# A change to a kernel

A Trainium2 kernel in raw Bass. Each change is traced through the code before it is run; then its result is given, and at the end why.

## The inputs

From the reference program:

~~~python
kernel_name = 'mk_conv_seq_d2_conv_nhwc768_r2_0c302d'
_drawn_inputs = setup_inputs
def setup_inputs(seed: int=0):
    np.random.seed(seed)
    _w = jnp.asarray
    def _rec_inputs():
        import jax
        import jax.numpy as jnp
        _gk = jax.random.key(seed)
        x = -2.692e-05 + 0.9999 * jax.random.normal(jax.random.fold_in(_gk, 1), (4, 45, 90, 384), jnp.float32)
        return x
    x = _rec_inputs()
    def _L0_conv_setup():
        import jax, jax.numpy as jnp
        import numpy as np
        NUM_BLOCKS = 8
        BLOCK = 48
        FACTOR = 1
        LAM = 0.01
        FRAC = 1.0
        SCALE = 0.02
        def _softshrink(v, lam):
            return jnp.where(v > lam, v - lam, jnp.where(v < -lam, v + lam, 0.0))
        key = jax.random.key(seed)
        k1, k2, k3, k4, k5 = jax.random.split(key, 5)
        B, H, W, C = (4, 45, 90, 384)
        x = jax.random.normal(k1, (B, H, W, C), jnp.float32)
        w1 = SCALE * jax.random.normal(k2, (2, NUM_BLOCKS, BLOCK, BLOCK * FACTOR), jnp.float32)
        b1 = SCALE * jax.random.normal(k3, (2, NUM_BLOCKS, BLOCK * FACTOR), jnp.float32)
        w2 = SCALE * jax.random.normal(k4, (2, NUM_BLOCKS, BLOCK * FACTOR, BLOCK), jnp.float32)
        b2 = SCALE * jax.random.normal(k5, (2, NUM_BLOCKS, BLOCK), jnp.float32)
        return {'x': x, 'w1': w1, 'b1': b1, 'w2': w2, 'b2': b2}
    _L0_conv_all = _L0_conv_setup()
    _L0_conv_in = {k: v for k, v in _L0_conv_all.items() if k in ('w1', 'b1', 'w2', 'b2')}
    del _L0_conv_all
    def _L1_conv_setup():
        import jax, jax.numpy as jnp
        import numpy as np
        NUM_BLOCKS = 8
        SPARSITY = 0.01
        HARD_FRAC = 1.0
        HSF = 1
        SCALE = 0.02
        def _softshrink(v, lam):
            return jnp.sign(v) * jnp.maximum(jnp.abs(v) - lam, 0.0)
        key = jax.random.key(seed)
        ks = jax.random.split(key, 5)
        B, H, W, C = (4, 45, 90, 384)
        nb, bs = (NUM_BLOCKS, C // NUM_BLOCKS)
        x = jax.random.normal(ks[0], (B, H, W, C), jnp.float32)
        w1 = SCALE * jax.random.normal(ks[1], (2, nb, bs, bs * HSF), jnp.float32)
        b1 = SCALE * jax.random.normal(ks[2], (2, nb, bs * HSF), jnp.float32)
        w2 = SCALE * jax.random.normal(ks[3], (2, nb, bs * HSF, bs), jnp.float32)
        b2 = SCALE * jax.random.normal(ks[4], (2, nb, bs), jnp.float32)
        return {'x': x, 'w1': w1, 'b1': b1, 'w2': w2, 'b2': b2}
    _L1_conv_all = _L1_conv_setup()
    _L1_conv_in = {k: v for k, v in _L1_conv_all.items() if k in ('w1', 'b1', 'w2', 'b2')}
    del _L1_conv_all
    return {'x': x, 'L0_conv_w1': _L0_conv_in['w1'], 'L0_conv_b1': _L0_conv_in['b1'], 'L0_conv_w2': _L0_conv_in['w2'], 'L0_conv_b2': _L0_conv_in['b2'], 'L1_conv_w1': _L1_conv_in['w1'], 'L1_conv_b1': _L1_conv_in['b1'], 'L1_conv_w2': _L1_conv_in['w2'], 'L1_conv_b2': _L1_conv_in['b2']}
def setup_inputs(seed=0):
    import zlib
    import numpy as np
    out = dict(_drawn_inputs(seed))
    spreads = {}
    factors = {'L0_conv_w1': 8.0,
     'L0_conv_b1': 8.0,
     'L0_conv_w2': 8.0,
     'L0_conv_b2': 8.0,
     'L1_conv_w1': 4.64,
     'L1_conv_b1': 8.0,
     'L1_conv_w2': 3.845,
     'L1_conv_b2': 3.753}
    for name, (base, spread) in spreads.items():
        noise = np.random.default_rng([zlib.crc32(name.encode()), seed]).standard_normal(out[name].shape)
        drawn = base * np.exp(spread * noise) if base else spread * noise
        out[name] = jnp.asarray(drawn.astype(out[name].dtype))
    for name, factor in factors.items():
        out[name] = (out[name] * factor).astype(out[name].dtype)
    return out
~~~

## The kernel

This version passes the check below.

~~~python
from contextlib import ExitStack
import numpy as np
import concourse.bass as bass
from concourse import mybir
F32 = mybir.dt.float32
ALU = mybir.AluOpType
ACT = mybir.ActivationFunctionType
B, H, W, C = 4, 45, 90, 384
KW, KWP = 23, 24
BS, NBLK = 48, 8
LAM = 0.01
HALVES = 2
HC = C // HALVES
TASKS = B * HALVES
STEP = 4
STEPS = -(-KW // STEP)
NSTEPS = TASKS * STEPS
GROUPS = -(-H // 4)
XCH = 8
NXC = -(-H // XCH)
IMGS, FS, BT, JR = 3, 4, 3, 3
JSETS = [(0, 3), (3, 6), (6, 9), (9, 11), (11, 12)]
KH = [0] + [k for j in range(1, H // 2 + 1) for k in (j, H - j)]
def constants():
    norm = 1 / np.sqrt(H * W)
    w, kw, h, kh = np.arange(W), np.arange(KWP), np.arange(H), np.array(KH)
    parts = {}
    def put(name, rows, *at):
        full = np.zeros((128, rows.shape[1]))
        for a in at or (0,):
            full[a:a + rows.shape[0]] = rows
        parts[name] = full
    aw = 2 * np.pi * (np.outer(w, kw) % W) / W
    live = kw < KW
    put("w_fwd", np.concatenate([np.cos(aw) * live, -np.sin(aw) * live], 1))
    ah = 2 * np.pi * (np.outer(h, kh) % H) / H
    co, si = np.cos(ah) * norm, np.sin(ah) * norm
    put("h_fwd", np.stack([np.concatenate([co, -si], 1), np.concatenate([si, co], 1)], 1).reshape(2 * H, 2 * H))
    put("h_inv_re", -np.concatenate([co.T, si.T], 1), 0, 64)
    put("h_inv_im", -np.concatenate([-si.T, co.T], 1), 0, 64)
    weight = np.where(kw == 0, 1.0, 2.0)[:KW, None]
    ai = aw.T[:KW]
    put("w_inv", np.stack([np.cos(ai) * weight, -np.sin(ai) * weight], 1).reshape(2 * KW, W), 0, 64)
    put("ident", np.eye(128))
    sign = np.ones((128, 1))
    sign[BS:2 * BS] = -1
    put("sign", sign)
    lam = np.zeros((128, 1))
    lam[[BS, 64 + BS]] = LAM
    put("lam", lam)
    at, where = 0, {}
    for name, a in parts.items():
        where[name] = (at, a.shape[1])
        at += a.shape[1]
    return np.concatenate(list(parts.values()), 1).astype(np.float32), where
def kws(g):
    return min(STEP, KW - STEP * (g % STEPS))
def schedule():
    order = [("fwd", 0, g) for g in range(GROUPS)] + [("x", 1, None)]
    order += [("load", 0), ("load", 1), ("a", 0)]
    fillers = [[] for _ in range(NSTEPS + 1)]
    for s in range(NSTEPS):
        t, i = divmod(s, STEPS)
        if i < 3 and t + 1 < TASKS:
            fillers[s] = [("fwd", t + 1, 4 * i + k) for k in range(4)]
        if i >= 3 and t > 0:
            fillers[s] = [("inv", t - 1, 4 * (i - 3) + k) for k in range(4)]
    for s in range(NSTEPS + 1):
        t, i = divmod(s, STEPS)
        fill = list(fillers[s])
        if s + 2 < NSTEPS:
            order.append(("load", s + 2))
        if i == 2 and 0 < t < TASKS:
            order += [("rows", t - 1, j) for j in range(JR)]
        if s > 0:
            order.append(("c1", s - 1))
        order += fill[0:1]
        if s < NSTEPS:
            order.append(("c0", s))
        if s > 0:
            order.append(("d1", s - 1))
        order += fill[1:2]
        if s < NSTEPS:
            order.append(("d0", s))
        if s + 1 < NSTEPS:
            order.append(("a", s + 1))
        if s > 0:
            order.append(("t", s - 1))
        order += fill[2:3]
        if s > 0:
            order.append(("e", s - 1))
        order += fill[3:4]
    order += [("rows", TASKS - 1, j) for j in range(JR)]
    order += [("inv", TASKS - 1, g) for g in range(GROUPS)]
    return order
def spectral_layers(nc, x, l0_w1, l0_b1, l0_w2, l0_b2, l1_w1, l1_b1, l1_w2, l1_b2, const, out, where):
    ctx = ExitStack()
    with ctx:
        sb = lambda name, shape: ctx.enter_context(nc.sbuf_tensor(name, shape, F32))
        sem = lambda name: ctx.enter_context(nc.semaphore(name))
        scr_f = [nc.dram_tensor(f"scr_f{t}", (H, 2, KWP, HC), F32, kind="Internal").ap() for t in range(TASKS)]
        scr_i = [nc.dram_tensor(f"scr_i{t}", (KWP, 2, H, HC), F32, kind="Internal").ap() for t in range(TASKS)]
        img = [sb(f"img{k}", [128, H, HC]) for k in range(IMGS)]
        cst = sb("cst", [128, const.shape[1]])
        K = {n: cst[:, a:a + m] for n, (a, m) in where.items()}
        w10 = sb("w10", [128, 2, HALVES, 2, 64])
        w20 = sb("w20", [128, HALVES, 2, 64])
        w1 = sb("w1", [128, 2, HALVES * 2, 2 * BS + 1])
        w21 = sb("w21", [128, NBLK, 2 * BS])
        bias0 = sb("bias0", [128, HALVES, 2])
        bias1 = sb("bias1", [128, NBLK])
        fs = [sb(f"fs{k}", [128, 2 * HC]) for k in range(FS)]
        bt = [sb(f"bt{k}", [128, STEP * HC + 16]) for k in range(BT)]
        xs = [sb(f"xs{k}", [128, 2, STEP, 2 * H]) for k in range(2)]
        o10 = sb("o10", [128, 2, STEP * H])
        p0 = sb("p0", [128, 2, STEP * H])
        ev = sb("ev", [128, 2, H])
        nt = [sb(f"nt{k}", [128, 2, STEP, 64]) for k in range(2)]
        o11 = sb("o11", [128, 4, STEP, 64])
        p1 = sb("p1", [128, 2, 2 * HC])
        ns = sb("ns", [128, 2, 4, 2, BS])
        et = [sb(f"et{k}", [128, STEP, HC]) for k in range(2)]
        jr = [sb(f"jr{k}", [128, 3, 2 * HC]) for k in range(JR)]
        ps = ctx.enter_context(nc.psum_tensor("ps", [128, 8, 512], F32))
        P0, P1, P2, P3 = 0, 2, 4, 6
        c_ld = sem("const_loaded")
        w_clr = [sem("l0_weights_cleared"), sem("l1_weights_cleared")]
        w_ld = [sem("l0_weights_loaded"), sem("l1_weights_loaded")]
        w_ok = sem("weights_ready")
        pads = sem("pads_cleared")
        x_ld = [[sem(f"x{k}_{c}_loaded") for c in range(NXC)] for k in range(IMGS)]
        x_first = [[sem(f"x{k}_{c}_first_loaded") for c in range(NXC)] for k in range(2)]
        y_st = [[sem(f"y{k}_{c}_stored") for c in range(NXC)] for k in range(IMGS)]
        f_mm, f_cp = sem("fwd_product"), sem("fwd_copied")
        f_st = [sem(f"f{k}_stored") for k in range(FS)]
        b_ld = [sem(f"b{k}_loaded") for k in range(BT)]
        a_mm, a_act, a_dve = sem("a_product"), sem("a_copied_act"), sem("a_copied_dve")
        c0_mm, c0_act, c0_dve = sem("c0_product"), sem("c0_relu_act"), sem("c0_relu_dve")
        d0_mm, d0_p, d0_ss, d0_ev, d0_sym, re_ok = (sem("d0_product"), sem("d0_clipped"), sem("d0_shrunk"), sem("d0_kw0_shrunk"),
                                                  sem("d0_kw0_even"), sem("re_added"))
        c1_mm, c1_act, c1_dve = sem("c1_product"), sem("c1_relu_act"), sem("c1_relu_dve")
        d1_mm, d1_p, d1_ss = sem("d1_product"), sem("d1_clipped"), sem("d1_shrunk")
        t_mm, t_add = sem("t_product"), sem("t_added")
        e_mm, e_act, e_dve = sem("e_product"), sem("e_copied_act"), sem("e_copied_dve")
        e_st = [sem(f"e{k}_stored") for k in range(2)]
        j_ld = [sem(f"j{k}_loaded") for k in range(JR)]
        i_mm, i_add = sem("inv_product"), sem("inv_added")
        order = schedule()
        NT = NSTEPS
        jset = {g: j for j, (a, b) in enumerate(JSETS) for g in range(a, b)}
        def bank_of(t, j):
            n = t * len(JSETS) + j
            return n % JR, n // JR
        def set_dmas(j):
            return 1 if JSETS[j][0] == GROUPS - 1 else 2
        def rows_landed(t, j):
            k, _ = bank_of(t, j)
            n = t * len(JSETS) + j
            return sum(16 * set_dmas(m % len(JSETS)) for m in range(k, n + 1, JR))
        def f_dmas(g):
            return 1 if g == GROUPS - 1 else 2
        def f_stored(t, g):
            n = t * GROUPS + g
            return sum(16 * f_dmas(m % GROUPS) for m in range(n % FS, n + 1, FS))
        def hrows(g):
            return 4 * g, min(4 * g + 4, H)
        def x_loaded(t, c):
            k, used = t % IMGS, t // IMGS
            if k < 2:
                return (x_ld[k][c], 16 * used) if used else (x_first[k][c], 16)
            return x_ld[k][c], 16 * (used + 1)
        def block_no(t, n):
            return 4 * (t % HALVES) + n
        block = ctx.enter_context(nc.Block())
        @block.sync
        def _(sp):
            sp.dma_start(cst[:, :], const).then_inc(c_ld, 16)
            for c in range(NXC):
                r0, r1 = c * XCH, min(c * XCH + XCH, H)
                sp.dma_start(img[0][0:W, r0:r1, :], x[0, r0:r1, :, 0:HC].rearrange("h w c -> w h c")).then_inc(x_first[0][c], 16)
            for kind, *what in order:
                if kind == "fwd":
                    t, g = what
                    n, (h0, h1) = t * GROUPS + g, hrows(g)
                    k = n % FS
                    sp.wait_ge(f_cp, n + 1)
                    for r in range(f_dmas(g)):
                        a, b = h0 + 2 * r, min(h0 + 2 * r + 2, h1)
                        sp.dma_start(scr_f[t][a:b].rearrange("h e k c -> (e k) h c"),
                                     fs[k][64 * r:64 * r + 2 * KWP, 0:(b - a) * HC].rearrange("q (h c) -> q h c", c=HC)).then_inc(f_st[k], 16)
                if kind == "load":
                    s, = what
                    t, i = divmod(s, STEPS)
                    if i == 0:
                        for g in range(GROUPS - FS, GROUPS):
                            sp.wait_ge(f_st[(t * GROUPS + g) % FS], f_stored(t, g))
                    if s >= BT:
                        sp.wait_ge(a_mm, 2 * (s - BT + 1))
                    rows = scr_f[t].rearrange("h e k c -> (h e) k c")[:, STEP * i:STEP * i + kws(s), :]
                    sp.dma_start(bt[s % BT][0:2 * H, 0:kws(s) * HC].rearrange("p (k c) -> p k c", c=HC), rows).then_inc(b_ld[s % BT], 16)
                if kind == "e":
                    s, = what
                    t, i = divmod(s, STEPS)
                    sp.wait_ge(e_act, s + 1)
                    sp.wait_ge(e_dve, s + 1)
                    sp.dma_start(scr_i[t][STEP * i:STEP * i + STEP].rearrange("k e h c -> (e h) k c"),
                                 et[s % 2][0:2 * H, :, :]).then_inc(e_st[s % 2], 16)
                if kind == "rows" or (kind == "inv" and what[1] in (2, 5)):
                    t, j = what if kind == "rows" else (what[0], jset[what[1]] + JR)
                    k, used = bank_of(t, j)
                    if j == 0:
                        for e in range(2):
                            sp.wait_ge(e_st[(t * STEPS + STEPS - 1 - e) % 2], 16 * ((t * STEPS + STEPS - 1 - e) // 2 + 1))
                    if used:
                        m = t * len(JSETS) + j - JR
                        sp.wait_ge(i_mm, m // len(JSETS) * GROUPS + JSETS[m % len(JSETS)][1])
                    g0, g1 = JSETS[j]
                    rows = scr_i[t].rearrange("k e h c -> (k e) h c")
                    if g0 == GROUPS - 1:
                        sp.dma_start(jr[k][0:2 * KWP, 0, 0:HC], rows[:, 4 * g0, :]).then_inc(j_ld[k], 16)
                    else:
                        four = rows[:, 4 * g0:4 * g1, :].rearrange("q (g r s) c -> q g r (s c)", r=2, s=2)
                        for r in range(2):
                            sp.dma_start(jr[k][64 * r:64 * r + 2 * KWP, 0:g1 - g0, :], four[:, :, r, :]).then_inc(j_ld[k], 16)
        @block.gpsimd
        def _(pool):
            nc.gpsimd.memset(w10[:], 0.0).then_inc(w_clr[0], 1)
            nc.gpsimd.memset(w20[:], 0.0).then_inc(w_clr[0], 1)
            nc.gpsimd.memset(bias0[:], 1.0).then_inc(w_clr[0], 1)
            pool.wait_ge(w_clr[0], 3)
            for ab in range(2):
                pool.dma_start(w10[64 * ab:64 * ab + BS, 0, :, :, 0:BS].rearrange("i f q o -> i (f q) o"),
                               l0_w1[0, ab::2].rearrange("n i o -> i n o")).then_inc(w_ld[0], 16)
            for q in range(2):
                for f in range(HALVES):
                    n = 4 * f + 2 * q
                    pool.dma_start(w20[64 * q:64 * q + BS, f, :, 0:BS], l0_w2[0, n:n + 2].rearrange("n i o -> i n o")).then_inc(w_ld[0], 16)
                    pool.dma_start(w20[64 * q + BS:64 * q + BS + 1, f, :, 0:BS], l0_b2[0:1, n:n + 2]).then_inc(w_ld[0], 16)
                    pool.dma_start(bias0[64 * q:64 * q + BS, f, :], l0_b1[0, n:n + 2].rearrange("n o -> o n"), allow_slow_non_contiguous=True).then_inc(w_ld[0], 16)
            for c in range(NXC):
                r0, r1 = c * XCH, min(c * XCH + XCH, H)
                pool.wait_ge(x_first[1][c], 16)
                pool.dma_start(img[2][0:W, r0:r1, :], x[1, r0:r1, :, 0:HC].rearrange("h w c -> w h c")).then_inc(x_ld[2][c], 16)
            def refill(t, c):
                k, t1 = t % IMGS, t + IMGS
                if t1 < TASKS:
                    r0, r1 = c * XCH, min(c * XCH + XCH, H)
                    b, f = divmod(t1, HALVES)
                    pool.wait_ge(y_st[k][c], 16 * (t // IMGS + 1))
                    pool.dma_start(img[k][0:W, r0:r1, :], x[b, r0:r1, :, f * HC:(f + 1) * HC].rearrange("h w c -> w h c")).then_inc(x_ld[k][c], 16)
            for kind, *what in order:
                if kind == "d0":
                    s, = what
                    pool.wait_ge(a_act, s + 1)
                    pool.wait_ge(a_dve, s + 1)
                    pool.wait_ge(d0_ss, 2 * s + 2)
                    pool.wait_ge(d0_sym, 2 * (s // STEPS + 1))
                    re = xs[s % 2][:, :, 0:kws(s), 0:H]
                    nc.gpsimd.tensor_tensor(re, re, nt[s % 2][:, :, 0:kws(s), 0:H], ALU.subtract).then_inc(re_ok, 1)
                if kind == "inv" and (what[1] % 2 == 1 or what[1] == GROUPS - 1):
                    t, g = what
                    c, k, (b, f) = g // 2, t % IMGS, divmod(t, HALVES)
                    r0, r1 = c * XCH, min(c * XCH + XCH, H)
                    pool.wait_ge(i_add, t * GROUPS + g + 1)
                    pool.dma_start(out[b, r0:r1, :, f * HC:(f + 1) * HC].rearrange("h w c -> w h c"), img[k][0:W, r0:r1, :]).then_inc(y_st[k][c], 16)
                    if c > 0:
                        refill(t, c - 1)
                if kind == "load" and what[0] % STEPS == 2 and what[0] // STEPS >= 2:
                    refill(what[0] // STEPS - 2, NXC - 1)
            for t in range(TASKS - IMGS, TASKS):
                for c in range(NXC):
                    pool.wait_ge(y_st[t % IMGS][c], 16 * (t // IMGS + 1))
        @block.scalar
        def _(act):
            act.wait_ge(w_clr[1], 3)
            for ab in range(2):
                for src in range(2):
                    for o in range(2):
                        act.dma_start(w1[64 * ab:64 * ab + BS, src, :, o * BS:(o + 1) * BS],
                                      l1_w1[src ^ o, ab::2].rearrange("n i o -> i n o")).then_inc(w_ld[1], 16)
            for i in range(2):
                for o in range(2):
                    act.dma_start(w21[i * BS:(i + 1) * BS, :, o * BS:(o + 1) * BS], l1_w2[i ^ o].rearrange("n i o -> i n o")).then_inc(w_ld[1], 16)
            for o in range(2):
                act.dma_start(w21[2 * BS:2 * BS + 1, :, o * BS:(o + 1) * BS], l1_b2[o:o + 1]).then_inc(w_ld[1], 16)
                act.dma_start(bias1[o * BS:(o + 1) * BS, :], l1_b1[o].rearrange("n o -> o n"), allow_slow_non_contiguous=True).then_inc(w_ld[1], 16)
            for kind, *what in order:
                if kind == "fwd":
                    t, g = what
                    n, (h0, h1) = t * GROUPS + g, hrows(g)
                    k, rows, cols = n % FS, (112, 2 * KWP)[g == GROUPS - 1], min(2, h1 - h0) * HC
                    if n >= FS:
                        act.wait_ge(f_st[k], f_stored((n - FS) // GROUPS, (n - FS) % GROUPS))
                    act.wait_ge(f_mm, n + 1)
                    nc.scalar.activation(fs[k][0:rows, 0:cols], ps[0:rows, P3 + g % 2, 0:cols], ACT.Copy).then_inc(f_cp, 1)
                if kind == "x":
                    for c in range(NXC):
                        r0, r1 = c * XCH, min(c * XCH + XCH, H)
                        act.dma_start(img[1][0:W, r0:r1, :], x[0, r0:r1, :, HC:2 * HC].rearrange("h w c -> w h c")).then_inc(x_first[1][c], 16)
                if kind == "a":
                    s, = what
                    act.wait_ge(a_mm, 2 * s + 1)
                    nc.scalar.activation(xs[s % 2][:, 0, 0:kws(s), :], ps[:, P0, 0:kws(s) * 2 * H].rearrange("p (k m) -> p k m", m=2 * H), ACT.Copy).then_inc(a_act, 1)
                if kind == "c0":
                    s, = what
                    if s == 0:
                        act.wait_ge(w_ok, 5)
                    act.wait_ge(c0_mm, s + 1)
                    nc.scalar.activation(o10[:, 0, 0:kws(s) * H], ps[:, P1, 0:kws(s) * H], ACT.Relu,
                                         bias=bias0[:, s // STEPS % HALVES, 0:1]).then_inc(c0_act, 1)
                if kind == "d0":
                    s, = what
                    act.wait_ge(d0_mm, s + 1)
                    nc.scalar.activation(p0[:, :, 0:kws(s) * H], ps[:, P1:P1 + 2, 0:kws(s) * H], ACT.Relu).then_inc(d0_p, 1)
                if kind == "c1":
                    s, = what
                    n = kws(s) * H
                    for q in range(2):
                        b = block_no(s // STEPS, 2 * q)
                        act.wait_ge(c1_mm, 2 * s + 2)
                        nc.scalar.activation(o11[0:2 * BS + 1, 2 * q, 0:kws(s), 0:H],
                                             ps[0:2 * BS + 1, P2, q * STEP * H:q * STEP * H + n].rearrange("p (k m) -> p k m", m=H), ACT.Relu, bias=bias1[0:2 * BS + 1, b:b + 1]).then_inc(c1_act, 1)
                if kind == "d1":
                    s, = what
                    for p in range(2):
                        rows = 64 + H if 2 * p + 2 <= kws(s) else H
                        act.wait_ge(d1_mm, 2 * s + p + 1)
                        nc.scalar.activation(p1[0:rows, p, :], ps[0:rows, P2 + p, 0:2 * HC], ACT.Relu).then_inc(d1_p, 1)
                if kind == "e":
                    s, = what
                    if s >= 2:
                        act.wait_ge(e_st[s % 2], 16 * (s // 2))
                    act.wait_ge(e_mm, s + 1)
                    nc.scalar.activation(et[s % 2][0:2 * H, 0::2, :], ps[0:2 * H, P0, 0:2 * HC].rearrange("p (k c) -> p k c", c=HC), ACT.Copy).then_inc(e_act, 1)
        @block.vector
        def _(dve):
            nc.vector.memset(w1[:], 0.0).then_inc(w_clr[1], 1)
            nc.vector.memset(w21[:], 0.0).then_inc(w_clr[1], 1)
            nc.vector.memset(bias1[:], 1.0).then_inc(w_clr[1], 1)
            nc.vector.memset(ps[:, P3:P3 + 2, :], 0.0).then_inc(pads, 1)
            for t in bt:
                nc.vector.memset(t[:, STEP * HC:], 0.0).then_inc(pads, 1)
            for t in (o11, *nt):
                nc.vector.memset(t[:], 0.0).then_inc(pads, 1)
            dve.wait_ge(c_ld, 16)
            dve.wait_ge(w_ld[0], 16 * 14)
            nc.vector.tensor_scalar(w10[:, 1], w10[:, 0], -1.0, None, ALU.mult).then_inc(w_ok, 1)
            v = w20[:, :, :, 0:BS].rearrange("p f n o -> p (f n) o")
            nc.vector.tensor_scalar(v, v, K["lam"], 0.5, ALU.add, ALU.mult).then_inc(w_ok, 1)
            dve.wait_ge(w_ld[1], 16 * 16)
            v = w1[0:112, 1, :, 0:BS]
            nc.vector.tensor_scalar(v, v, -1.0, None, ALU.mult).then_inc(w_ok, 1)
            v = w21[0:2 * BS, :, 0:BS]
            nc.vector.tensor_scalar(v, v, K["sign"][0:2 * BS, :], None, ALU.mult).then_inc(w_ok, 1)
            v = w21[2 * BS:2 * BS + 1, :, :]
            nc.vector.tensor_scalar(v, v, LAM, None, ALU.add).then_inc(w_ok, 1)
            dve.wait_ge(w_ok, 5)
            for kind, *what in order:
                if kind == "a":
                    s, = what
                    dve.wait_ge(a_mm, 2 * s + 2)
                    nc.vector.tensor_copy(xs[s % 2][:, 1, 0:kws(s), :], ps[:, P0 + 1, 0:kws(s) * 2 * H].rearrange("p (k m) -> p k m", m=2 * H)).then_inc(a_dve, 1)
                if kind == "c0":
                    s, = what
                    dve.wait_ge(c0_mm, s + 1)
                    nc.vector.tensor_scalar(o10[:, 1, 0:kws(s) * H], ps[:, P1 + 1, 0:kws(s) * H],
                                            bias0[:, s // STEPS % HALVES, 1:2], 0.0, ALU.add, ALU.max).then_inc(c0_dve, 1)
                if kind == "d0":
                    s, = what
                    n, t0, even = kws(s), nt[s % 2], s % STEPS == 0
                    dve.wait_ge(d0_p, s + 1)
                    for q in range(2):
                        if even:
                            nc.vector.scalar_tensor_tensor(out=ev[:, q, :], in0=p0[:, q, 0:H], scalar=LAM, in1=ps[:, P1 + q, 0:H],
                                                           op0=ALU.min, op1=ALU.subtract).then_inc(d0_ev, 1)
                        k0 = int(even)
                        nc.vector.scalar_tensor_tensor(out=t0[:, q, k0:n, 0:H], in0=p0[:, q, k0 * H:n * H].rearrange("p (k m) -> p k m", m=H), scalar=LAM,
                                                       in1=ps[:, P1 + q, k0 * H:n * H].rearrange("p (k m) -> p k m", m=H),
                                                       op0=ALU.min, op1=ALU.subtract).then_inc(d0_ss, 1)
                    if even:
                        dve.wait_ge(d0_ev, 2 * (s // STEPS + 1))
                        one, two = (ev[:, :, k:H:2].unsqueeze(3).to_broadcast([128, 2, H // 2, 2]) for k in (1, 2))
                        nc.vector.tensor_tensor(t0[:, :, 0, 1:H].rearrange("p q (j r) -> p q j r", r=2), one, two, ALU.add).then_inc(d0_sym, 1)
                        nc.vector.tensor_tensor(t0[:, :, 0, 0:1], ev[:, :, 0:1], ev[:, :, 0:1], ALU.add).then_inc(d0_sym, 1)
                if kind == "c1":
                    s, = what
                    n = kws(s) * H
                    for q in range(2):
                        b = block_no(s // STEPS, 2 * q + 1)
                        dve.wait_ge(c1_mm, 2 * s + 2)
                        nc.vector.tensor_scalar(o11[0:2 * BS + 1, 2 * q + 1, 0:kws(s), 0:H],
                                                ps[0:2 * BS + 1, P2 + 1, q * STEP * H:q * STEP * H + n].rearrange("p (k m) -> p k m", m=H),
                                                bias1[0:2 * BS + 1, b:b + 1], 0.0, ALU.add, ALU.max).then_inc(c1_dve, 1)
                if kind == "d1":
                    s, = what
                    for p in range(2):
                        rows = 64 + H if 2 * p + 2 <= kws(s) else H
                        dve.wait_ge(d1_p, 2 * s + p + 1)
                        nc.vector.scalar_tensor_tensor(out=ns[0:rows, p].rearrange("p n r c -> p (n r c)"), in0=p1[0:rows, p, :], scalar=2 * LAM,
                                                       in1=ps[0:rows, P2 + p, 0:2 * HC], op0=ALU.min, op1=ALU.subtract).then_inc(d1_ss, 1)
                if kind == "t":
                    s, = what
                    dve.wait_ge(t_mm, s + 1)
                    for p in range(2):
                        rows = 64 + H if 2 * p + 2 <= kws(s) else H
                        v = ns[0:rows, p, :, 0, :]
                        nc.vector.tensor_tensor(v, ps[0:rows, P2 + p, 0:256].rearrange("p (n c) -> p n c", c=64)[:, :, 0:BS], v, ALU.add).then_inc(t_add, 1)
                if kind == "e":
                    s, = what
                    n = kws(s) // 2
                    if s >= 2:
                        dve.wait_ge(e_st[s % 2], 16 * (s // 2))
                    dve.wait_ge(e_mm, s + 1)
                    nc.vector.tensor_copy(et[s % 2][0:2 * H, 1:2 * n:2, :], ps[0:2 * H, P0 + 1, 0:n * HC].rearrange("p (k c) -> p k c", c=HC)).then_inc(e_dve, 1)
                if kind == "inv":
                    t, g = what
                    h0, h1 = hrows(g)
                    dve.wait_ge(i_mm, t * GROUPS + g + 1)
                    y = img[t % IMGS][0:W, h0:h1, :]
                    if h1 - h0 == 4:
                        y, p = y.rearrange("p (r s) c -> p r (s c)", r=2), ps[0:W, P3:P3 + 2, 0:2 * HC]
                    else:
                        y, p = y.rearrange("p h c -> p (h c)"), ps[0:W, P3, 0:HC]
                    nc.vector.tensor_tensor(y, p, y, ALU.add).then_inc(i_add, 1)
        @block.tensor
        def _(pe):
            mm = nc.tensor.matmul
            pe.wait_ge(c_ld, 16)
            pe.wait_ge(pads, 1)
            tenant = [[], []]
            def vacate(bank):
                for sem_, n in tenant[bank]:
                    pe.wait_ge(sem_, n)
            for kind, *what in order:
                if kind == "fwd":
                    t, g = what
                    h0, h1 = hrows(g)
                    if g % 2 == 0:
                        pe.wait_ge(*x_loaded(t, g // 2))
                    vacate(g % 2)
                    for r in range(f_dmas(g)):
                        a, b = h0 + 2 * r, min(h0 + 2 * r + 2, h1)
                        last = mm(ps[64 * r:64 * r + 2 * KWP, P3 + g % 2, 0:(b - a) * HC], K["w_fwd"][0:W, :],
                                  img[t % IMGS][0:W, a:b, :].rearrange("p h c -> p (h c)"), start=True, stop=True)
                    last.then_inc(f_mm, 1)
                    tenant[g % 2] = [(f_cp, t * GROUPS + g + 1)]
                if kind == "inv":
                    t, g = what
                    j = jset[g]
                    k, _ = bank_of(t, j)
                    if g == JSETS[j][0]:
                        pe.wait_ge(j_ld[k], rows_landed(t, j))
                    vacate(0)
                    at = g - JSETS[j][0]
                    if g == GROUPS - 1:
                        last = mm(ps[0:W, P3, 0:HC], K["w_inv"][0:2 * KW, :], jr[k][0:2 * KW, at, 0:HC], start=True, stop=True)
                    else:
                        vacate(1)
                        for r in range(2):
                            last = mm(ps[0:W, P3 + r, 0:2 * HC], K["w_inv"][64 * r:64 * r + 2 * KW, :], jr[k][64 * r:64 * r + 2 * KW, at, :], start=True, stop=True)
                        tenant[1] = [(i_add, t * GROUPS + g + 1)]
                    last.then_inc(i_mm, 1)
                    tenant[0] = [(i_add, t * GROUPS + g + 1)]
                if kind == "a":
                    s, = what
                    if s < BT:
                        pe.wait_ge(pads, 2 + s)
                    if s >= 3:
                        pe.wait_ge(e_act, s - 2)
                        pe.wait_ge(e_dve, s - 2)
                    pe.wait_ge(b_ld[s % BT], 16 * (s // BT + 1))
                    for q in range(2):
                        for k in range(kws(s)):
                            for ab in range(2):
                                at = k * HC + (2 * q + ab) * BS
                                last = mm(ps[64 * ab:64 * ab + 64, P0 + q, k * 2 * H:(k + 1) * 2 * H], bt[s % BT][0:2 * H, at:at + 64],
                                          K["h_fwd"][0:2 * H, :], start=True, stop=True)
                        last.then_inc(a_mm, 1)
                if kind == "c0":
                    s, = what
                    n, f, xt = kws(s) * H, s // STEPS % HALVES, xs[s % 2]
                    if s == 0:
                        pe.wait_ge(w_ok, 5)
                    pe.wait_ge(a_act, s + 1)
                    pe.wait_ge(a_dve, s + 1)
                    if s > 0:
                        pe.wait_ge(d0_ss, 2 * s)
                    for im in range(2):
                        for ab in range(2):
                            for q in range(2):
                                k = slice(64 * ab, 64 * ab + BS)
                                last = mm(ps[64 * q:64 * q + 64, P1 + ab, 0:n], w10[k, im, f, q, :], xt[k, q, 0:kws(s), im * H:(im + 1) * H],
                                          start=im == 0, stop=im == 1)
                    last.then_inc(c0_mm, 1)
                if kind == "d0":
                    s, = what
                    n, f = kws(s) * H, s // STEPS % HALVES
                    pe.wait_ge(c0_act, s + 1)
                    pe.wait_ge(c0_dve, s + 1)
                    for q in range(2):
                        for ab in range(2):
                            k = slice(64 * q, 64 * q + BS + 1)
                            last = mm(ps[64 * ab:64 * ab + 64, P1 + q, 0:n], w20[k, f, ab, :], o10[k, ab, 0:n], start=True, stop=True)
                    last.then_inc(d0_mm, 1)
                if kind == "c1":
                    s, = what
                    n, f, xt = kws(s) * H, s // STEPS % HALVES, xs[s % 2]
                    pe.wait_ge(re_ok, s + 1)
                    if s > 0:
                        pe.wait_ge(t_add, 2 * s)
                    for q in range(2):
                        for im in range(2):
                            for ab in range(2):
                                k = slice(64 * ab, 64 * ab + BS)
                                last = mm(ps[0:2 * BS + 1, P2 + ab, q * STEP * H:q * STEP * H + n], w1[k, im, 2 * f + q, :],
                                          xt[k, q, 0:kws(s), im * H:(im + 1) * H], start=im == 0, stop=im == 1)
                        last.then_inc(c1_mm, 1)
                if kind == "d1":
                    s, = what
                    if s == 0:
                        pe.wait_ge(pads, 7)
                    pe.wait_ge(c1_act, 2 * s + 2)
                    pe.wait_ge(c1_dve, 2 * s + 2)
                    for p in range(2):
                        kw = min(2, kws(s) - 2 * p)
                        rows = 64 + H if kw == 2 else H
                        for b in range(4):
                            last = mm(ps[0:rows, P2 + p, b * 2 * BS:(b + 1) * 2 * BS],
                                      o11[0:2 * BS + 1, b, 2 * p:2 * p + kw, :].rearrange("p k m -> p (k m)")[:, 0:rows],
                                      w21[0:2 * BS + 1, block_no(s // STEPS, b), :], start=True, stop=True)
                        last.then_inc(d1_mm, 1)
                if kind == "t":
                    s, = what
                    pe.wait_ge(d1_ss, 2 * s + 2)
                    for p in range(2):
                        kw = min(2, kws(s) - 2 * p)
                        rows = 64 + H if kw == 2 else H
                        for q in range(2):
                            last = nc.tensor.transpose(ps[0:rows, P2 + p, 128 * q:128 * q + 128],
                                                       nt[s % 2][:, q, 2 * p:2 * p + kw, :].rearrange("p k m -> p (k m)")[:, 0:rows], K["ident"])
                    last.then_inc(t_mm, 1)
                if kind == "e":
                    s, = what
                    if s + 2 < NT:
                        pe.wait_ge(a_act, s + 3)
                        pe.wait_ge(a_dve, s + 3)
                    pe.wait_ge(t_add, 2 * s + 2)
                    for p in range(2):
                        for im in range(2):
                            for r in range(min(2, kws(s) - 2 * p)):
                                k = slice(64 * r, 64 * r + H)
                                last = mm(ps[0:2 * H, P0 + r, p * HC:(p + 1) * HC], K[("h_inv_re", "h_inv_im")[im]][k, :],
                                          ns[k, p, :, im, :], start=im == 0, stop=im == 1)
                    last.then_inc(e_mm, 1)
            pe.wait_ge(i_add, TASKS * GROUPS)
    return nc
def kernel(**inputs):
    import concourse.bacc as bacc
    from concourse.bass_utils import run_bass_kernel_spmd
    nc = bacc.Bacc("TRN2", target_bir_lowering=False, num_devices=1)
    const, where = constants()
    arrays, args = {}, []
    names = ["x"] + [f"L{l}_conv_{n}" for l in range(2) for n in ("w1", "b1", "w2", "b2")]
    for name in names:
        arrays[name] = np.ascontiguousarray(inputs[name])
    arrays["const"] = const
    for name, a in arrays.items():
        args.append(nc.dram_tensor(name, a.shape, mybir.dt.from_np(a.dtype), kind="ExternalInput").ap())
    out = nc.dram_tensor("y", (B, H, W, C), F32, kind="ExternalOutput").ap()
    spectral_layers(nc, *args, out, where)
    r = run_bass_kernel_spmd(nc, [arrays], core_ids=[0])
    return r.results[0]["y"]
~~~

## The check

Each version is built for the chip and then run in the instruction-level simulator with its race detector on. The run must end, and the outputs must be finite and agree with the reference within bounds. A version can fail by a data race, a semaphore race, a deadlock, NaN or inf, wrong values, a read of memory that it has not written, or a refusal by the build. The simulator fills memory that was never written with NaN and refuses most reads of bytes that still belong to an earlier tile. The race detector takes semaphore waits and drains, with what follows from them, as order. Queue order serves between TensorE's matmuls and transposes, except in the row-tile case below; on another engine it does not order a compute instruction's write after an earlier compute instruction's read, whatever the distance. It also counts as data races, when nothing orders them, two engines on one PSUM bank and 32-partition quadrant, reads included; two matmuls from different row tiles of one tiling mode into one bank and quadrant; and two Pool instructions in which different Q7 cores both read or both write the same 16 partitions, the cores being counted from each operand's start partition. A wait on an engine's compute instruction covers its earlier compute instructions. Most reads of SBUF or PSUM bytes last written under another tensor's name are refused, padding included.

## Change 1, to the kernel above

~~~diff
--- before.py
+++ after.py
@@ -32,7 +32,7 @@
         parts[name] = full
     aw = 2 * np.pi * (np.outer(w, kw) % W) / W
     live = kw < KW
-    put("w_fwd", np.concatenate([np.cos(aw) * live, -np.sin(aw) * live], 1))
+    put("w_fwd", np.concatenate([np.cos(aw) * live, -np.sin(aw) * live, np.zeros((W, 64 - 2 * KWP))], 1))
     ah = 2 * np.pi * (np.outer(h, kh) % H) / H
     co, si = np.cos(ah) * norm, np.sin(ah) * norm
     put("h_fwd", np.stack([np.concatenate([co, -si], 1), np.concatenate([si, co], 1)], 1).reshape(2 * H, 2 * H))
@@ -40,7 +40,8 @@
     put("h_inv_im", -np.concatenate([-si.T, co.T], 1), 0, 64)
     weight = np.where(kw == 0, 1.0, 2.0)[:KW, None]
     ai = aw.T[:KW]
-    put("w_inv", np.stack([np.cos(ai) * weight, -np.sin(ai) * weight], 1).reshape(2 * KW, W), 0, 64)
+    rows = np.stack([np.cos(ai) * weight, -np.sin(ai) * weight], 1).reshape(2 * KW, W)
+    put("w_inv", np.concatenate([rows, np.zeros((2 * KW, 128 - W))], 1), 0, 64)
     put("ident", np.eye(128))
     sign = np.ones((128, 1))
     sign[BS:2 * BS] = -1
@@ -128,6 +129,9 @@
         w_ld = [sem("l0_weights_loaded"), sem("l1_weights_loaded")]
         w_ok = sem("weights_ready")
         pads = sem("pads_cleared")
+        x_clr = [sem(f"x{k}_spare_rows_cleared") for k in range(IMGS)]
+        x_odd = sem("x0_odd_chunks_spare_rows_cleared")
+        j_clr = sem("inverse_rows_spare_cleared")
         x_ld = [[sem(f"x{k}_{c}_loaded") for c in range(NXC)] for k in range(IMGS)]
         x_first = [[sem(f"x{k}_{c}_first_loaded") for c in range(NXC)] for k in range(2)]
         y_st = [[sem(f"y{k}_{c}_stored") for c in range(NXC)] for k in range(IMGS)]
@@ -177,6 +181,7 @@
             sp.dma_start(cst[:, :], const).then_inc(c_ld, 16)
             for c in range(NXC):
                 r0, r1 = c * XCH, min(c * XCH + XCH, H)
+                sp.wait_ge(x_odd if c % 2 else x_clr[0], c // 2 + 1)
                 sp.dma_start(img[0][0:W, r0:r1, :], x[0, r0:r1, :, 0:HC].rearrange("h w c -> w h c")).then_inc(x_first[0][c], 16)
             for kind, *what in order:
                 if kind == "fwd":
@@ -194,6 +199,8 @@
                     if i == 0:
                         for g in range(GROUPS - FS, GROUPS):
                             sp.wait_ge(f_st[(t * GROUPS + g) % FS], f_stored(t, g))
+                    if s < BT:
+                        sp.wait_ge(pads, 1 + s)
                     if s >= BT:
                         sp.wait_ge(a_mm, 2 * (s - BT + 1))
                     rows = scr_f[t].rearrange("h e k c -> (h e) k c")[:, STEP * i:STEP * i + kws(s), :]
@@ -211,6 +218,8 @@
                     if j == 0:
                         for e in range(2):
                             sp.wait_ge(e_st[(t * STEPS + STEPS - 1 - e) % 2], 16 * ((t * STEPS + STEPS - 1 - e) // 2 + 1))
+                    if not used:
+                        sp.wait_ge(j_clr, j + 1)
                     if used:
                         m = t * len(JSETS) + j - JR
                         sp.wait_ge(i_mm, m // len(JSETS) * GROUPS + JSETS[m % len(JSETS)][1])
@@ -224,6 +233,9 @@
                             sp.dma_start(jr[k][64 * r:64 * r + 2 * KWP, 0:g1 - g0, :], four[:, :, r, :]).then_inc(j_ld[k], 16)
         @block.gpsimd
         def _(pool):
+            for c in range(1, NXC, 2):
+                nc.gpsimd.memset(img[0][64:128, c * XCH:min(c * XCH + XCH, H), :], 0.0).then_inc(x_odd, 1)
+            pool.wait_ge(x_odd, NXC // 2)
             nc.gpsimd.memset(w10[:], 0.0).then_inc(w_clr[0], 1)
             nc.gpsimd.memset(w20[:], 0.0).then_inc(w_clr[0], 1)
             nc.gpsimd.memset(bias0[:], 1.0).then_inc(w_clr[0], 1)
@@ -237,6 +249,8 @@
                     pool.dma_start(w20[64 * q:64 * q + BS, f, :, 0:BS], l0_w2[0, n:n + 2].rearrange("n i o -> i n o")).then_inc(w_ld[0], 16)
                     pool.dma_start(w20[64 * q + BS:64 * q + BS + 1, f, :, 0:BS], l0_b2[0:1, n:n + 2]).then_inc(w_ld[0], 16)
                     pool.dma_start(bias0[64 * q:64 * q + BS, f, :], l0_b1[0, n:n + 2].rearrange("n o -> o n"), allow_slow_non_contiguous=True).then_inc(w_ld[0], 16)
+            nc.gpsimd.memset(img[2][64:128, :, :], 0.0).then_inc(x_clr[2], 1)
+            pool.wait_ge(x_clr[2], 1)
             for c in range(NXC):
                 r0, r1 = c * XCH, min(c * XCH + XCH, H)
                 pool.wait_ge(x_first[1][c], 16)
@@ -294,6 +308,7 @@
                     act.wait_ge(f_mm, n + 1)
                     nc.scalar.activation(fs[k][0:rows, 0:cols], ps[0:rows, P3 + g % 2, 0:cols], ACT.Copy).then_inc(f_cp, 1)
                 if kind == "x":
+                    act.wait_ge(x_clr[1], 1)
                     for c in range(NXC):
                         r0, r1 = c * XCH, min(c * XCH + XCH, H)
                         act.dma_start(img[1][0:W, r0:r1, :], x[0, r0:r1, :, HC:2 * HC].rearrange("h w c -> w h c")).then_inc(x_first[1][c], 16)
@@ -334,14 +349,18 @@
                     nc.scalar.activation(et[s % 2][0:2 * H, 0::2, :], ps[0:2 * H, P0, 0:2 * HC].rearrange("p (k c) -> p k c", c=HC), ACT.Copy).then_inc(e_act, 1)
         @block.vector
         def _(dve):
+            for c in range(0, NXC, 2):
+                nc.vector.memset(img[0][64:128, c * XCH:min(c * XCH + XCH, H), :], 0.0).then_inc(x_clr[0], 1)
             nc.vector.memset(w1[:], 0.0).then_inc(w_clr[1], 1)
             nc.vector.memset(w21[:], 0.0).then_inc(w_clr[1], 1)
             nc.vector.memset(bias1[:], 1.0).then_inc(w_clr[1], 1)
-            nc.vector.memset(ps[:, P3:P3 + 2, :], 0.0).then_inc(pads, 1)
             for t in bt:
-                nc.vector.memset(t[:, STEP * HC:], 0.0).then_inc(pads, 1)
-            for t in (o11, *nt):
                 nc.vector.memset(t[:], 0.0).then_inc(pads, 1)
+            for t in (o11, *nt, ns):
+                nc.vector.memset(t[:], 0.0).then_inc(pads, 1)
+            for t in jr:
+                nc.vector.memset(t[:], 0.0).then_inc(j_clr, 1)
+            nc.vector.memset(img[1][64:128, :, :], 0.0).then_inc(x_clr[1], 1)
             dve.wait_ge(c_ld, 16)
             dve.wait_ge(w_ld[0], 16 * 14)
             nc.vector.tensor_scalar(w10[:, 1], w10[:, 0], -1.0, None, ALU.mult).then_inc(w_ok, 1)
@@ -426,7 +445,6 @@
         def _(pe):
             mm = nc.tensor.matmul
             pe.wait_ge(c_ld, 16)
-            pe.wait_ge(pads, 1)
             tenant = [[], []]
             def vacate(bank):
                 for sem_, n in tenant[bank]:
@@ -440,8 +458,8 @@
                     vacate(g % 2)
                     for r in range(f_dmas(g)):
                         a, b = h0 + 2 * r, min(h0 + 2 * r + 2, h1)
-                        last = mm(ps[64 * r:64 * r + 2 * KWP, P3 + g % 2, 0:(b - a) * HC], K["w_fwd"][0:W, :],
-                                  img[t % IMGS][0:W, a:b, :].rearrange("p h c -> p (h c)"), start=True, stop=True)
+                        last = mm(ps[64 * r:64 * r + 64, P3 + g % 2, 0:(b - a) * HC], K["w_fwd"],
+                                  img[t % IMGS][:, a:b, :].rearrange("p h c -> p (h c)"), start=True, stop=True)
                     last.then_inc(f_mm, 1)
                     tenant[g % 2] = [(f_cp, t * GROUPS + g + 1)]
                 if kind == "inv":
@@ -453,18 +471,16 @@
                     vacate(0)
                     at = g - JSETS[j][0]
                     if g == GROUPS - 1:
-                        last = mm(ps[0:W, P3, 0:HC], K["w_inv"][0:2 * KW, :], jr[k][0:2 * KW, at, 0:HC], start=True, stop=True)
+                        last = mm(ps[:, P3, 0:HC], K["w_inv"][0:64, :], jr[k][0:64, at, 0:HC], start=True, stop=True)
                     else:
                         vacate(1)
                         for r in range(2):
-                            last = mm(ps[0:W, P3 + r, 0:2 * HC], K["w_inv"][64 * r:64 * r + 2 * KW, :], jr[k][64 * r:64 * r + 2 * KW, at, :], start=True, stop=True)
+                            last = mm(ps[:, P3 + r, 0:2 * HC], K["w_inv"][64 * r:64 * r + 64, :], jr[k][64 * r:64 * r + 64, at, :], start=True, stop=True)
                         tenant[1] = [(i_add, t * GROUPS + g + 1)]
                     last.then_inc(i_mm, 1)
                     tenant[0] = [(i_add, t * GROUPS + g + 1)]
                 if kind == "a":
                     s, = what
-                    if s < BT:
-                        pe.wait_ge(pads, 2 + s)
                     if s >= 3:
                         pe.wait_ge(e_act, s - 2)
                         pe.wait_ge(e_dve, s - 2)
@@ -473,8 +489,8 @@
                         for k in range(kws(s)):
                             for ab in range(2):
                                 at = k * HC + (2 * q + ab) * BS
-                                last = mm(ps[64 * ab:64 * ab + 64, P0 + q, k * 2 * H:(k + 1) * 2 * H], bt[s % BT][0:2 * H, at:at + 64],
-                                          K["h_fwd"][0:2 * H, :], start=True, stop=True)
+                                last = mm(ps[64 * ab:64 * ab + 64, P0 + q, k * 2 * H:(k + 1) * 2 * H], bt[s % BT][:, at:at + 64],
+                                          K["h_fwd"], start=True, stop=True)
                         last.then_inc(a_mm, 1)
                 if kind == "c0":
                     s, = what
@@ -488,7 +504,7 @@
                     for im in range(2):
                         for ab in range(2):
                             for q in range(2):
-                                k = slice(64 * ab, 64 * ab + BS)
+                                k = slice(64 * ab, 64 * ab + 64)
                                 last = mm(ps[64 * q:64 * q + 64, P1 + ab, 0:n], w10[k, im, f, q, :], xt[k, q, 0:kws(s), im * H:(im + 1) * H],
                                           start=im == 0, stop=im == 1)
                     last.then_inc(c0_mm, 1)
@@ -499,7 +515,7 @@
                     pe.wait_ge(c0_dve, s + 1)
                     for q in range(2):
                         for ab in range(2):
-                            k = slice(64 * q, 64 * q + BS + 1)
+                            k = slice(64 * q, 64 * q + 64)
                             last = mm(ps[64 * ab:64 * ab + 64, P1 + q, 0:n], w20[k, f, ab, :], o10[k, ab, 0:n], start=True, stop=True)
                     last.then_inc(d0_mm, 1)
                 if kind == "c1":
@@ -511,7 +527,7 @@
                     for q in range(2):
                         for im in range(2):
                             for ab in range(2):
-                                k = slice(64 * ab, 64 * ab + BS)
+                                k = slice(64 * ab, 64 * ab + 64)
                                 last = mm(ps[0:2 * BS + 1, P2 + ab, q * STEP * H:q * STEP * H + n], w1[k, im, 2 * f + q, :],
                                           xt[k, q, 0:kws(s), im * H:(im + 1) * H], start=im == 0, stop=im == 1)
                         last.then_inc(c1_mm, 1)
@@ -548,7 +564,7 @@
                     for p in range(2):
                         for im in range(2):
                             for r in range(min(2, kws(s) - 2 * p)):
-                                k = slice(64 * r, 64 * r + H)
+                                k = slice(64 * r, 64 * r + 64)
                                 last = mm(ps[0:2 * H, P0 + r, p * HC:(p + 1) * HC], K[("h_inv_re", "h_inv_im")[im]][k, :],
                                           ns[k, p, :, im, :], start=im == 0, stop=im == 1)
                     last.then_inc(e_mm, 1)
~~~

### Trace

1. The hunks, in order:
 - `w_fwd` grows from 48 to 64 columns. `w_inv` grows from 90 to 128 columns and is still placed at rows 0 and 64.
 - New semaphores: `x_clr` (3, since `IMGS` = 3), `x_odd`, `j_clr`.
 - SP: image 0 chunk loads wait on `x_odd` or `x_clr[0]`; `load` waits on `pads` for s < 3; unused `jr` banks wait on `j_clr`.
 - Pool: memsets of `img[0][64:128]` odd chunks and of `img[2][64:128]`, each followed by a wait.
 - ACT: waits `x_clr[1]` before the image 1 loads.
 - DVE: memsets of even chunks of `img[0]`, all of `bt`, `ns`, `jr` and `img[1][64:128]`. The PSUM memset goes.
 - PE: two `pads` waits go. The matmuls fwd, inv, a, c0, d0, c1 and e use 64 or 128 contraction rows; fwd writes 64 partitions and inv writes 128.

2. Constants. `put` fills a 128-row zero array, so `w_fwd` and `h_fwd` are zero in rows 90..127, `h_inv_*` in 45..63 and 109..127, and `w_inv` in 46..63 and 110..127. Widths are 64+90+90+90+128+128+1+1 = 592, against 538 before: 216 more bytes per partition. The named SBUF tensors come to about 174,200 bytes, far below the roughly 208 KiB that the Trainium skill's SBUF page gives as usable. Semaphores: 94 earlier plus 5 is 99, under the 256 on the core, of which some are reserved.

3. Image rows 90..127, now read by `img[t % IMGS][:, a:b, :]`. NXC = 6. Even chunks 0, 2, 4 are cleared by DVE, taking `x_clr[0]` to 1, 2, 3; odd chunks 1, 3, 5 by Pool, taking `x_odd` to 1, 2, 3. SP waits for `c // 2 + 1`: c=0 → 1, c=3 → `x_odd` 2, c=5 → `x_odd` 3. Each matches the memset of its own chunk. Rows 64..89 are then overwritten by the ordered DMA. PE waits `x_first[0][c]`, whose DMA follows SP's wait, so the memset is ordered before the read too.
 Image 1: DVE memset, ACT's `act.wait_ge(x_clr[1], 1)`, loads, `x_first[1]`. Image 2: Pool memset, `pool.wait_ge(x_clr[2], 1)`, loads, `x_ld[2]`. Does a later writer touch rows 90 and up? `refill` and the inverse add use `0:W` only, so the zeros last through all eight tasks.

4. Pool cores. A memset starting at partition 64 puts core 0 on partitions 64..79, while `w10[:]` puts core 4 there. Could these be unordered? `pool.wait_ge(x_odd, NXC // 2)` waits for 3 before the full-height memsets; `pool.wait_ge(w_clr[0], 3)` stands between those and the `img[2]` memset; `x_clr[2]` is waited before the later `tensor_tensor`. The three odd-chunk memsets share one start partition, hence the same cores. All pairs are separated.

5. fwd output and the lost PSUM memset. ACT reads `ps[0:112, P3 + g % 2, 0:cols]`. Previously rows 48..63 needed the memset. Now r=0 writes 0..63 and r=1 writes 64..127, all `cols`, with `start=True`. For g=11 only r=0 runs (192 columns) and ACT reads 48 rows and 192 columns. Every read byte is written. Both column halves have K = 128, one row tile, on different quadrants. `vacate` still guards readers.

6. `pads` count. Increments: `bt` 3, then `o11`, `nt0`, `nt1`, `ns` 4, total 7; `pe.wait_ge(pads, 7)` in d1 is therefore still reachable and now includes `ns`. SP waits 1, 2, 3 for s = 0, 1, 2, matching bt0, bt1, bt2. PE's removed wait is replaced through `b_ld`: memset, SP wait, DMA, `b_ld`, PE. The bt row write over the memset is ordered by the same wait.

7. Stage a reads `bt[:, at:at+64]` over 128 rows. Largest `at` is 3·192 + 3·48 = 720, ending at 784, the exact width. Rows 90..127 are zero and `h_fwd` is zero there. At kws = 3 (i=5) the end is 528+64 = 592; columns 576..591 hold earlier finite data and only feed output rows 48..63 of a half.

8. c0 and c1 contract rows 48..63 and 112..127. Is `xs` defined there? Stage a writes 64 partitions per `ab`, and both copies take all 128 partitions, so it is finite. Pool's subtraction also covers all 128 from `nt`, which d0 writes for all 128. `w10` is memset fully and its DMAs touch 48 rows per half; `w10[:, 1]` is the negation, still zero there. `w1` is memset fully, its DMAs write 0..47 and 64..111, and the sign change covers 0:112. Finite times zero adds nothing. The wait on `w_ok` 5 orders the weights before PE. Reuse of `xs` by a(s+2) follows `a_mm`, a PE instruction later than c1(s).

9. d0 contracts to row 63 of each half. `w20` rows 49..63: the update is (0 + lam)·0.5, and `lam` is nonzero only at 48 and 112, so they stay zero. `o10` is written for 128 partitions: about 1.0 in the spare rows, from `bias0`. Finite, multiplied by zero.

10. Stage e reads `ns` rows 45..63 and 109..127. Rows 109..127 come from the memset. Rows 45..63 are the memset's zeros or what d1 wrote with rows = 109, from `o11` columns 45..63 that are zero. For kws=3, p=1, only r=0 runs; rows 45..63 hold earlier finite values. The ns memset against DVE's own later write: `dve.wait_ge(w_ok, 5)` waits a later DVE instruction and so covers the memset. d1(s+1) on DVE waits `d1_p`, which follows a PE matmul after e(s), so its overwrite of the wider read is ordered.

11. inv reads `jr` rows 0..63 or 64..127. DMAs fill 48 rows per half, including rows 46, 47 for kw=23. Are those finite? At s%6 = 5, `et` index 3 is not rewritten, but `et[s % 2]` got it at s-2, so it is finite; the matching `w_inv` rows are zero. Rows 48..63 are from the memset. Unused banks occur only at t=0, j=0..2, bank k=j, and SP waits `j_clr` ≥ j+1, exactly that bank's memset. The last group reads `jr[k][0:64, 0, 0:HC]`, covered. The output takes all 128 partitions of P3 and P3+1 after `vacate`, with DVE reading 90.

12. Row tiles. K of 45..49 took a 64-row tile already. c0 and c1 separate `ab` by bank, d0 separates `q` by bank, e and inv separate `r` by bank. No two row tiles of one tiling mode meet in one bank and quadrant. Widened outputs stay within 512 columns.

13. Deadlock. The new memsets precede any wait on DVE, and Pool's odd memsets precede its waits. ACT's `x_clr[1]` wait needs only DVE's opening run. SP's waits need only those same memsets. The weight chain (`w_clr[1]` 3, `w_ld[1]` 16·16, `w_ld[0]` 16·14) is unchanged. No cycle forms.

14. Weighing. No fault was found. The riskiest new access is the 128-row image read, which depends on rows 90..127 being written and finite in each chunk. It is closed by `sp.wait_ge(x_odd if c % 2 else x_clr[0], c // 2 + 1)` and its counterparts for images 1 and 2. The Pool core split is closed by `pool.wait_ge(x_odd, NXC // 2)`. The forecast is a pass.

Verdict before the run: it passes the check (chance of passing: 93 in 100).

### Result

The version passed the check.

## Why change 1 passed

A near version failed with a data race:

~~~text
RaceCondition: Serialization hazard (Pool instruction with Q7 core 0 writing SBUF partitions 64-79 then Pool instruction with Q7 core 4 writing SBUF partitions 64-79): the earlier instruction is Pool instruction #7 and engine Pool is only synchronized with Pool instructions through #4 when the current instruction issues; two Q7 cores both reading, or both writing, the same 16 SBUF partitions at the same time can corrupt data and hang the Pool engine (seen on trn2 hardware). Make the Pool engine wait for the earlier instruction's completion before it issues the current one.
Earlier instruction:
[cut]
~~~

From that version to this one:

~~~diff
--- before.py
+++ after.py
@@ -236,4 +236,5 @@
             for c in range(1, NXC, 2):
                 nc.gpsimd.memset(img[0][64:128, c * XCH:min(c * XCH + XCH, H), :], 0.0).then_inc(x_odd, 1)
+            pool.wait_ge(x_odd, NXC // 2)
             nc.gpsimd.memset(w10[:], 0.0).then_inc(w_clr[0], 1)
             nc.gpsimd.memset(w20[:], 0.0).then_inc(w_clr[0], 1)
~~~

It passes because no two Pool memsets with different core splits are left unordered. The three odd-chunk memsets of `img[0][64:128, ...]` start at partition 64, so Q7 core 0 serves partitions 64-79. `nc.gpsimd.memset(w10[:], 0.0)` starts at partition 0, so core 4 serves those partitions. The two tensors share no bytes, yet both instructions write the same 16 partitions through different cores.

`pool.wait_ge(x_odd, NXC // 2)` waits for 3, and exactly three increments exist (c = 1, 3, 5).

The near version lacks only that line. Its message names core 0, then core 4, both writing partitions 64-79, with Pool synchronized through #4 while the earlier instruction is #7. The message as printed names no tensors; the pair is likely the last odd-chunk memset and the `w10` memset.

The later change of split is closed too: `pool.wait_ge(w_clr[0], 3)` precedes the `img[2][64:128]` memset, and `pool.wait_ge(x_clr[2], 1)` follows it.

The deciding rule, that two Q7 cores must not both write the same 16 partitions unordered, comes from the check and the message, which calls it seen on trn2 hardware. The Trainium skill's GPSIMD engine reference adds that consecutive Pool instructions are no barrier between Q7 cores.

The trace in hindsight. The forecast was right. Step 4 decided it: it compared the cores by start partition, found core 0 against core 4 on partitions 64..79, and closed the pair with the `x_odd` wait that the near version lacks. Its remark that the three odd-chunk memsets share a start partition, hence the same cores, also holds. Recounted and confirmed: 592 constant columns against 538, 174,200 bytes of SBUF, 94 + 5 = 99 semaphores, 7 increments of `pads`. The pass settles, for the simulator, the doubts about finite spare rows in steps 7 to 11 and about row tiles in step 12; the chip was not run.

To carry over. When a Pool memset starting at a partition other than 0 is added beside full-height Pool instructions, work out which Q7 core serves each 16 partitions in both, and look for a completion wait between them even where the tensors share no bytes.
